# A change to a kernel

A Trainium2 kernel in raw Bass. Each change is traced through the code before it is run; then its result is given, and at the end why.

## The inputs

From the reference program:

~~~python
kernel_name = 'mk_gnn_resnorm_d2_gnn_r8_31c97c'
~~~

The reference program's inputs, by name, type and shape:

~~~text
x: float32 [12500, 64]
src: int32 [400000]
dst: int32 [400000]
edge_attr_64: float32 [400000, 64]
L0_gnn_u: float32 [16, 64]
L0_gnn_W1: float32 [128, 64]
L0_gnn_b1: float32 [64]
L0_gnn_g1: float32 [64]
L0_gnn_be1: float32 [64]
L0_gnn_W2: float32 [128, 64]
L0_gnn_b2: float32 [64]
L0_gnn_g2: float32 [64]
L0_gnn_be2: float32 [64]
L1_gnn_W: float32 [64, 64]
L1_gnn_b: float32 [64]
L1_gnn_eps: float32 []
~~~

## The kernel

This version passes the check below. Parts that the changes do not touch are left out, as marked.

~~~python
import concourse.bass as bass
from concourse import mybir
from contextlib import ExitStack
class Chain:
    def __init__(self, engine, sem, base=0):
        self.engine, self.sem, self.base, self.n = engine, sem, base, 0
    def link(self, instruction):
        self.n += 1
        instruction.then_inc(self.sem, 1)
        self.engine.wait_ge(self.sem, self.base + self.n)
def reuse(engine, sem, n):
    if not (isinstance(n, int) and n == 0):
        engine.wait_ge(sem, n)
def at(k, each, offset):
    return k * each + offset
def wait_at(engine, sem, k, each, offset):
    if not isinstance(k, int) or k * each + offset > 0:
        engine.wait_ge(sem, k * each + offset)
# ... lines 19 to 25 left out
def gnn_kernel(nc, x, src, dst, edge, W1, b1, g1, be1, W2, b2, g2, be2, W3, b3, eps1, out):
# ... lines 27 to 31 left out
    AX = mybir.AxisListType.X
    ds = bass.ds
    P = 128
    NODES, D = x.shape
    EDGES = edge.shape[0]
    EPS = 1e-5
    TG = 5
    EG = TG * P
    S = 5
    G = EDGES // EG
    SB = G // S
    WIN = 48
    NW = -(-NODES // WIN)
    HC = TG * D
    NP = 125
# ... lines 47 to 49 left out
    PT = S * CT
# ... lines 51 to 53 left out
    BODY = 4 * S
# ... lines 55 to 71 left out
    with ctx:
# ... lines 73 to 75 left out
        def sem(name):
            in_use.append(nc.alloc_semaphore(name))
            return in_use[-1]
# ... lines 79 to 87 left out
        gathered_x = [ctx.enter_context(nc.semaphore(f"gathered_x{s}")) for s in range(2 * S)]
        gathered_x1 = [ctx.enter_context(nc.semaphore(f"gathered_x1{s}")) for s in range(2 * S)]
        gathered_general = ctx.enter_context(nc.semaphore("gathered_general"))
        table = sb(ctx, "table", [P, NODES + WIN])
# ... lines 92 to 97 left out
        ident = sb(ctx, "ident", [P, P])
        halves = sb(ctx, "halves", [P, P])
        window = sb(ctx, "window", [P, WIN])
# ... lines 101 to 117 left out
        PS = ctx.enter_context(nc.psum_tensor("PS", [P, 8, 512], fp32))
# ... lines 119 to 135 left out
        def load_windows(dve, i):
            dve.load(window_regs, base_row[0:1, ds(i, 1), 0:S].rearrange("o a q -> o (a q)"))
        def windows_of_turn(dve):
            return [dve.snap(reg, min_val=0, max_val=NODES - 1) for reg in window_regs]
        def index_tiles(rows):
            return rows[:, :].bitcast(fp32).rearrange("sb (q p j) -> sb q j p", q=S, j=TG)
        def turn_indices(pe, n, q, tiles, put):
            for j in range(TG):
                to = banks(2 * (n % 2), 2, P, TG * P)[:, j * P:j * P + SB]
                last = nc.tensor.transpose(to, tiles[:, q, j, :], ident[0:SB, 0:SB])
            last.then_inc(put, 1)
# ... lines 147 to 155 left out
        with ExitStack() as here:
# ... lines 157 to 162 left out
            with ExitStack() as prep:
                src_rows = sb(prep, "src_rows", [SB, S * EG], int32)
                iota_i = sb(prep, "iota_i", [P, WIN], int32)
# ... lines 166 to 173 left out
                with nc.Block() as block:
# ... lines 175 to 191 left out
                    def _(pool):
                        nc.gpsimd.memset(ident[:, :], 0.0).then_inc(s_zero, 1)
                        pool.wait_ge(s_zero, 1)
                        nc.gpsimd.affine_select(out=ident[:, :], in_=ident[:, :], compare_op=ALU.not_equal,
# ... lines 196 to 201 left out
                        nc.gpsimd.iota(iota_i[:, :], pattern=[[1, WIN]], base=0,
# ... lines 203 to 231 left out
            RING = 2 * S
            Z = sb(here, "Z", [P, RING, TG, 2 * D])
# ... lines 234 to 241 left out
            hot = sb(here, "hot_a", [P, 5, 2, TG, WIN], bf16)
# ... lines 243 to 254 left out
            e_loaded = [sem(f"e_loaded{r}") for r in range(RING)]
            gathered = gathered_x
# ... lines 257 to 269 left out
            with nc.Block() as block:
                @block.sync
                def _(sp):
                    def body(k, slots):
                        for s in range(slots):
                            wait_at(sp, rows_done, k, BODY, s + 1 - RING)
                            sp.dma_start(Z[:, s % RING, :, D:2 * D], edge_v[at(k, BODY, s)]).then_inc(e_loaded[s % RING], 16)
# ... lines 277 to 279 left out
                def _(pool):
                    for g in range(G):
                        r = g % RING
                        if g >= RING:
                            pool.wait_ge(rows_done, g + 1 - RING)
                            carry_wait(pool)
                        for j in range(TG):
# ... lines 287 to 290 left out
                            ).then_inc(gathered[r], 16)
                @block.tensor
                def _(pe):
# ... lines 294 to 299 left out
                    for c in range(0, G, 512):
                        n = min(512, G - c)
                        last = nc.tensor.matmul(PS[:, 4 + c // 512, 0:n], ones_row[:, :],
                                                base_f[0:1, c:c + n], start=True, stop=True)
                    last.then_inc(base_put, 1)
                    pe.wait_ge(s_w, 16 * WEIGHTS)
                    nc.tensor.transpose(PS[:, 6, 0:D], W3_sb[:, :, :].rearrange("o a i -> o (a i)"),
                                        ident[0:D, 0:D]).then_inc(w3_put, 1)
# ... lines 308 to 311 left out
                    def turn_rows(k, s):
                        r = s % RING
                        wait_at(pe, zt_taken, k, BODY, s - 1)
                        pe.wait_ge(e_loaded[r], at(k, 32, 16 * (s // RING) + 16))
                        pe.wait_ge(gathered[r], at(k, 32 * TG, 16 * TG * (s // RING) + 16 * TG))
                        for j in range(TG):
                            last = nc.tensor.transpose(banks(2 * (s % 2), 2, P, EG)[:, j * P:(j + 1) * P],
                                                       Z[:, r, j, :], ident[:, :])
                        last.then_inc(rows_done, 1)
                    def dense(k, s, alone):
                        q, ab = s // 2, s % 2
                        bank = 4 + 2 * (q % 2)
                        pe.wait_ge(zt_taken, at(k, BODY, s + 1))
                        if ab == 0:
                            wait_at(pe, h_ready, k, 10, q - 1)
                        for c in range(2):
                            nc.tensor.matmul(PS[ab * D:(ab + 1) * D, bank + c, 0:HC], W1_sb[:, :],
                                             ZT[:, s % 2, c * HC:(c + 1) * HC], start=True, stop=True)
                        if alone:
                            nc.tensor.matmul(PS[D:P, bank, 0:HC], W1_sb[:, :], ZT[:, s % 2, HC:2 * HC],
                                             start=True, stop=True)
                        pe.wait_ge(hot_ready, at(k, BODY, s + 1))
                        for j in range(TG):
                            last = nc.tensor.matmul(PS[0:D, bank + ab, HC:HC + WIN], ones_bf[:, :],
                                                    hot[:, q % 5, ab, j, :], start=(j == 0), stop=(j == TG - 1))
                        last.then_inc(dense_done, 1)
# ... lines 338 to 353 left out
                def _(act):
                    def store(k, q):
                        act.wait_ge(h_ready, at(k, 10, q + 1))
                        act.dma_start(h_dram[ds(at(k, BODY, 2 * q), 2)].rearrange("g f c -> (g f) c"),
                                      h_ring[:, q % 5, :]).then_inc(h_stored[q % 5], 16)
                    def body(k, slots):
                        for s in range(slots):
                            act.wait_ge(rows_done, at(k, BODY, s + 1))
                            wait_at(act, dense_done, k, BODY, s - 1)
                            act.activation(ZT[:, s % 2, :], banks(2 * (s % 2), 2, P, EG), ACT.Copy).then_inc(zt_taken, 1)
                            if s % 2 == 1 and not (isinstance(k, int) and k == 0 and s == 1):
# ... lines 365 to 374 left out
                def _(dve):
# ... lines 376 to 394 left out
                    chain.link(nc.vector.tensor_scalar(most[:, :], most[:, :], float(WIN - 1), None, ALU.is_gt))
                    chain.link(nc.vector.tensor_scalar(least[:, :], least[:, :], 0.0, None, ALU.is_lt))
                    nc.vector.tensor_tensor(bad[:, :], most[:, :], least[:, :], ALU.add).then_inc(bad_ready, 1)
                    for c in (0, D):
                        last = nc.vector.tensor_tensor(halves[:, c:c + D], ident[:, 0:D], ident[:, D:P], ALU.add)
                    chain.link(last)
# ... lines 401 to 407 left out
                    def one_hot(k, s):
                        wait_at(dve, dense_done, k, BODY, s + 1 - 10)
                        nc.vector.tensor_tensor(
                            hot[:, s // 2 % 5, s % 2, :, :], window[:, :].unsqueeze(1).to_broadcast([P, TG, WIN]),
                            rel5[:, ds(at(k, BODY, s), 1), :].rearrange("p g t -> p (g t)").unsqueeze(2)
                            .to_broadcast([P, TG, WIN]), ALU.is_equal).then_inc(hot_ready, 1)
                    def count(k, s, firsts):
                        wait_at(dve, count_added, k, BODY, s)
                        nc.vector.tensor_tensor(table[0:D, ds(firsts[s % S], WIN)], table[0:D, ds(firsts[s % S], WIN)],
                                                PS[0:D, 4 + s % 4, HC:HC + WIN], ALU.add).then_inc(count_added, 1)
                    def pair(k, q, firsts):
                        bank = 4 + 2 * (q % 2)
                        dve.wait_ge(dense_done, at(k, BODY, 2 * q + 2))
                        for c in range(2):
                            nc.vector.bn_stats(stats[:, ds(at(k, 120, 12 * q + 6 * c), 6)],
                                               PS[:, bank + c, 0:HC]).then_inc(stats_done, 1)
                        for s in (2 * q, 2 * q + 1):
                            count(k, s, firsts[s // S])
                        wait_at(dve, h_stored[q % 5], k, 32, 16 * (q // 5))
                        nc.vector.tensor_scalar(h_ring[:, q % 5, :].rearrange("p (c e) -> p c e", c=2),
                                                PS[:, bank:bank + 2, 0:HC], b1c[:, :], None,
                                                ALU.add).then_inc(h_ready, 1)
                    def body(k, slots):
                        firsts = {}
                        for q in range(slots // 2):
                            for t in range(-(-2 * q // S), (2 * q + 1) // S + 1):
                                firsts[t] = load_pair_windows(dve, at(k, 4, t), t % 2)
                            one_hot(k, 2 * q + 2)
                            pair(k, q, firsts)
                            if 2 * q + 3 < slots or slots == BODY:
                                one_hot(k, 2 * q + 3)
                        if slots < BODY:
# ... lines 440 to 442 left out
                            nc.vector.bn_stats(stats[:, 6 * (G - 1):6 * G], PS[:, bank, 0:HC]).then_inc(stats_done, 1)
                            count(k, 2 * q, firsts[0])
                            dve.wait_ge(h_stored[q % 5], 32 * k)
                            nc.vector.tensor_scalar(h_ring[0:D, q % 5, :].rearrange("p (c e) -> p c e", c=2),
                                                    PS[0:D, bank:bank + 2, 0:HC], b1c[0:D, :], None,
                                                    ALU.add).then_inc(h_ready, 1)
                    one_hot(0, 0)
                    one_hot(0, 1)
# ... lines 451 to 458 left out
                    nc.vector.tensor_tensor(var[:, :], moments[:, 1:2], off[:, :], ALU.add).then_inc(var_in, 1)
# ... lines 460 to 464 left out
                    chain.link(nc.vector.tensor_tensor(mean[:, :], mean[:, :], b1c[:, :], ALU.add))
# ... lines 466 to 468 left out
        def pass_b(here):
            hT = sb(here, "hT", [P, 5, EG])
            mT = sb(here, "mT", [P, 5, EG])
            msg = sb(here, "msg", [P, 5, TG, 2, D])
            hot = sb(here, "hot", [P, 5, 2, TG, WIN])
# ... lines 474 to 480 left out
            added = sem("added")
# ... lines 482 to 485 left out
            with nc.Block() as block:
                @block.sync
                def _(sp):
                    def body(k, slots):
                        for q in range(slots // 2):
                            wait_at(sp, silu_done, k, 10, q + 1 - 5)
                            sp.dma_start(hT[:, q % 5, :], h_dram[ds(at(k, BODY, 2 * q), 2)].rearrange("g f c -> (g f) c")
# ... lines 493 to 497 left out
                def _(act):
                    def silu(k, q, parts):
                        act.wait_ge(h_loaded[q % 5], at(k, 32, 16 * (q // 5) + 16))
# ... lines 501 to 503 left out
                    def take(k, q, slots):
                        act.wait_ge(turned, at(k, 10, q + 1))
                        wait_at(act, summed, k, 10, q + 1 - 5)
                        act.activation(msg[:, q % 5, DVE_TILES:TG, 0:slots, :], turned_rows(q, 1)[:, :, 0:slots, :],
# ... lines 508 to 517 left out
                def _(pe):
                    def turn_rows(k, q, parts):
                        pe.wait_ge(silu_done, at(k, 10, q + 1))
                        wait_at(pe, rows_dve, k, 10, q - 1)
                        wait_at(pe, rows_act, k, 10, q - 1)
                        for j in range(TG):
                            by_act = int(j >= DVE_TILES)
                            n = j - by_act * DVE_TILES
                            last = nc.tensor.transpose(PS[:, 2 * (q % 2) + by_act, n * P:n * P + parts],
                                                       mT[0:parts, q % 5, j * P:(j + 1) * P], ident[0:parts, 0:parts])
                        last.then_inc(turned, 1)
                    def segment_sum(k, q, slots):
                        for j in range(TG):
                            last = nc.tensor.matmul(
                                PS[0:slots * D, 4 + 2 * (q % 2), 0:slots * WIN].rearrange("p (a w) -> p a w", a=slots),
                                msg[:, q % 5, j, 0:slots, :].rearrange("p a c -> p (a c)"),
                                hot[:, q % 5, 0:slots, j, :], start=(j == 0), stop=(j == TG - 1))
                        last.then_inc(summed, 1)
                    def body(k, slots):
                        for q in range(slots // 2):
                            turn_rows(k, q + 1, D if slots < BODY and q + 1 == slots // 2 else P)
                            pe.wait_ge(rows_dve, at(k, 10, q + 1))
                            pe.wait_ge(rows_act, at(k, 10, q + 1))
                            pe.wait_ge(hot_ready, at(k, 10, q + 1))
                            wait_at(pe, added, k, BODY, 2 * q - 2)
                            segment_sum(k, q, 2)
                        if slots < BODY:
# ... lines 545 to 547 left out
                            pe.wait_ge(added, 2 * PAIRS - 2)
# ... lines 549 to 552 left out
                def _(dve):
                    def one_hot(k, q, slots):
                        wait_at(dve, summed, k, 10, q + 1 - 5)
                        nc.vector.tensor_tensor(
                            hot[:, q % 5, 0:slots, :, :].rearrange("p g t w -> p (g t) w"),
                            window[:, :].unsqueeze(1).to_broadcast([P, slots * TG, WIN]),
                            rel5[:, ds(at(k, BODY, 2 * q), slots), :].rearrange("p g t -> p (g t)").unsqueeze(2)
                            .to_broadcast([P, slots * TG, WIN]), ALU.is_equal).then_inc(hot_ready, 1)
                    def take(k, q, slots):
                        dve.wait_ge(turned, at(k, 10, q + 1))
                        wait_at(dve, summed, k, 10, q + 1 - 5)
                        nc.vector.tensor_copy(msg[:, q % 5, 0:DVE_TILES, 0:slots, :],
                                              turned_rows(q, 0)[:, :, 0:slots, :]).then_inc(rows_dve, 1)
                    def add(k, s, firsts):
                        dve.wait_ge(summed, at(k, 10, s // 2 + 1))
                        wait_at(dve, added, k, BODY, s)
                        first = firsts[s // S][s % S]
                        own = PS[s % 2 * D:(s % 2 + 1) * D, 4 + s % 4 // 2 * 2, s % 2 * WIN:(s % 2 + 1) * WIN]
                        nc.vector.tensor_tensor(table[D:P, ds(first, WIN)], table[D:P, ds(first, WIN)], own,
                                                ALU.add).then_inc(added, 1)
                    def body(k, slots):
                        firsts = {} if isinstance(k, int) and k == 0 else {-1: pair_windows(dve, 1)}
                        for q in range(slots // 2):
                            one_hot(k, q + 1, 1 if slots < BODY and q + 1 == slots // 2 else 2)
                            take(k, q, 2)
                            for s in (2 * q - 2, 2 * q - 1):
                                if s >= 0 and s % S == 0:
                                    firsts[s // S] = load_pair_windows(dve, at(k, 4, s // S), s // S % 2)
                                if s >= 0 or -1 in firsts:
                                    add(k, s, firsts)
                        if slots < BODY:
                            q = slots // 2
                            take(k, q, 1)
                            for s in (2 * q - 2, 2 * q - 1, 2 * q):
                                add(k, s, firsts)
                    one_hot(0, 0, 2)
# ... lines 589 to 591 left out
        def outside(dve, chain, cur, rel, base, parts):
            one = cur[:, 1, :]
            chain.link(nc.vector.tensor_scalar(cur[:, 0, :], rel, 0.0, None, ALU.is_lt))
            chain.link(nc.vector.tensor_scalar(one, rel, float(WIN - 1), None, ALU.is_gt))
            chain.link(nc.vector.tensor_tensor(cur[:, 0, :], cur[:, 0, :], one, ALU.add))
            chain.link(nc.vector.tensor_scalar(one, rel, base, 1.0, ALU.add, ALU.add))
            chain.link(nc.vector.tensor_tensor(cur[:, 0, :], cur[:, 0, :], one, ALU.mult))
            chain.link(nc.vector.tensor_scalar(cur[:, 0, :], cur[:, 0, :], -1.0, None, ALU.add))
        with ExitStack() as here:
            h_slot = sb(here, "h_slot", [D, EG])
            silu_slot = sb(here, "silu_slot", [D, EG])
            msg = sb(here, "msg_g", [P, TG, 2 * D])
            hot = sb(here, "hot_g", [P, TG, WIN])
# ... lines 605 to 608 left out
            msg_ready = sem("gb_msg_ready")
            hot_ready = sem("gb_hot_ready")
            summed = sem("gb_summed")
            added = sem("gb_added")
# ... lines 613 to 615 left out
            with nc.Block() as block:
# ... lines 617 to 632 left out
                def _(pe):
                    with pe.If(pe.value_load(flag[0:1, 0:1], min_val=0, max_val=1) > 0):
# ... lines 635 to 637 left out
                        with pe.Fori(0, G) as g:
                            pe.wait_ge(silu_done, g + 2)
                            pe.wait_ge(msg_ready, g + 1)
                            carry_wait(pe)
                            for j in range(TG):
                                last = nc.tensor.transpose(PS[:, 2, j * D:(j + 1) * D],
                                                           silu_slot[:, j * P:(j + 1) * P], ident[0:D, 0:D])
                            last.then_inc(turned, 1)
                            pe.wait_ge(msg_ready, g + 2)
                            carry_wait(pe)
                            with pe.Fori(0, NW) as w:
                                pe.wait_ge(hot_ready, g * NW + w + 1)
                                pe.wait_ge(added, g * NW + w + 1)
                                for j in range(TG):
                                    last = nc.tensor.matmul(PS[:, 1, 0:WIN], msg[:, j, :], hot[:, j, :],
                                                            start=(j == 0), stop=(j == TG - 1))
                                last.then_inc(summed, 1)
                @block.vector
                def _(dve):
                    with dve.If(dve.value_load(flag[0:1, 0:1], min_val=0, max_val=1) > 0):
                        nc.vector.memset(msg[:, :, 0:D], 1.0).then_inc(ones_set, 1)
                        dve.sem_inc(added, 1)
                        dve.sem_inc(moved_on, 1)
                        dve.sem_inc(msg_ready, 1)
                        with dve.Fori(0, G) as g:
                            chain = Chain(dve, gb_chain, g * 6)
                            dve.wait_ge(turned, g + 2)
                            nc.vector.tensor_copy(msg[:, :, D:2 * D],
                                                  PS[:, 2, 0:HC].rearrange("p (t c) -> p t c", c=D)
                                                  ).then_inc(msg_ready, 1)
# ... lines 668 to 671 left out
                            with dve.Fori(0, NW) as w:
                                dve.wait_ge(summed, g * NW + w + 1)
                                dve.wait_ge(moved_on, g * NW + w + 1)
                                nc.vector.tensor_tensor(
                                    hot[:, :, :], window[:, :].unsqueeze(1).to_broadcast([P, TG, WIN]),
                                    cur[:, 0, :].unsqueeze(2).to_broadcast([P, TG, WIN]),
                                    ALU.is_equal).then_inc(hot_ready, 1)
                                dve.wait_ge(hot_ready, g * NW + w + 1)
                                nc.vector.tensor_scalar(cur[:, 0, :], cur[:, 0, :], -float(WIN), None,
                                                        ALU.add).then_inc(moved_on, 1)
                                dve.wait_ge(summed, g * NW + w + 2)
                                dve.wait_ge(added, g * NW + w + 1)
                                nc.vector.tensor_tensor(table[:, ds(w * WIN, WIN)], table[:, ds(w * WIN, WIN)],
                                                        PS[:, 1, 0:WIN], ALU.add).then_inc(added, 1)
# ... lines 686 to 689 left out
        def norm_vector(dve, turned, sm, square, mean, var):
# ... lines 691 to 694 left out
            def turn(i):
# ... lines 696 to 698 left out
                nc.vector.tensor_tensor(z, z, banks(0, 3, NP, PT * D).rearrange("p (t c) -> p t c", c=D),
                                        ALU.add).then_inc(sm["z_ready"], 1)
# ... lines 701 to 706 left out
                if not isinstance(i, int):
# ... lines 708 to 731 left out
        def norm_turn_back(pe, i, s, sm, act_ring, act_ready, act_turned):
# ... lines 733 to 736 left out
            for t in range(CT):
                n = s * CT + t
                last = nc.tensor.transpose(banks(0, 3, NP, PT * D)[:, n * D:(n + 1) * D],
                                           act_ring[:, s, t * NP:(t + 1) * NP], ident[0:D, 0:D])
            last.then_inc(act_turned[s], 1)
        clear_semaphores()
        with ExitStack() as here:
            QUARTER = NODES // 4
# ... lines 745 to 782 left out
            def x1_tiles(half, s, a, b):
                return x1_halves[half][:, s * CT + a:s * CT + b, :]
# ... lines 785 to 788 left out
            with nc.Block() as block:
                @block.sync
                def _(sp):
# ... lines 792 to 799 left out
                    def turn(i, half, n):
                        for s in range(S):
                            sp.wait_ge(x1_ready[s], i + 1)
                            sp.dma_start(x1_v[:, ds((i * S + s) * (CT * D), CT * D)],
                                         x1_tiles(half, s, 0, CT).rearrange("p t c -> p (t c)")
                                         ).then_inc(x1_stored[half][s], 16)
# ... lines 806 to 811 left out
                def _(pool):
# ... lines 813 to 822 left out
                    sums = table[D:P, 3 * QUARTER:NODES]
                    pool.wait_ge(shares_in[3], 16)
                    nc.gpsimd.tensor_tensor(sums, sums, shares[D:P, 3, :], ALU.mult).then_inc(last_mean_done, 1)
# ... lines 826 to 828 left out
                def _(pe):
                    def turn(i):
                        for s in range(S):
# ... lines 832 to 834 left out
                            for u in range(2):
                                last = nc.tensor.transpose(PS[:, s, u * NP:(u + 1) * NP],
                                                           x_ring[:, s, 2 * u:2 * u + 2, :].rearrange("p t c -> p (t c)"),
                                                           ident[0:NP, 0:NP])
                            last.then_inc(x_turned[s], 1)
# ... lines 840 to 846 left out
                    def turn(i):
                        for s in range(S):
                            if not isinstance(i, int):
# ... lines 850 to 864 left out
                    def turn(i, half, n):
                        for s in range(S):
# ... lines 867 to 869 left out
                            for u in range(2):
                                last = nc.tensor.transpose(PS[:, s, u * NP:(u + 1) * NP],
                                                           x1_tiles(half, s, 2 * u, 2 * u + 2)
                                                           .rearrange("p t c -> p (t c)"), ident[0:NP, 0:NP])
                            last.then_inc(x1_turned[s], 1)
# ... lines 875 to 884 left out
                                act.activation(x_rows(i, s, odd), x_put(s, odd), ACT.Copy).then_inc(xT_ready[s], 1)
                    turn(0)
                    with act.Fori(1, PIECES) as i:
                        turn(i)
                    def turn(i):
                        for s in range(S):
                            act.wait_ge(h2_put, i * S + s + 1)
                            carry_wait(act)
                            act.activation(table_t[0:D, ds((i * S + s) * CT, CT), :],
                                           PS[0:D, s, 0:CN].rearrange("f (t p) -> f t p", t=CT),
                                           ACT.Identity, bias=b2c[:, :]).then_inc(h2_ready, 1)
                    turn(0)
                    with act.Fori(1, PIECES) as i:
                        turn(i)
                    act.wait_ge(var2_in, 1)
                    act.activation(root[:, :], moments[:, 1:2], ACT.Sqrt, bias=epsP[0:D, :]).then_inc(root2, 1)
                    act.wait_ge(bn2_ready, 1)
                    def silu(i):
                        for s in range(S):
                            reuse(act, act_turned[s], i)
                            carry_wait(act)
                            act.activation(act_ring[:, s, :].rearrange("f (t p) -> f t p", t=CT),
                                           table_t[0:D, ds((i * S + s) * CT, CT), :], ACT.Silu,
                                           bias=shift2[:, :], scale=scale2[:, :]).then_inc(act_ready[s], 1)
                    norm_act(act, norm_n, square, var_z, silu)
                    def turn(i):
                        for s in range(S):
                            act.wait_ge(x1_turned[s], i + 1)
                            carry_wait(act)
                            for odd in range(1 if s in ODD_BY_DVE else 2):
                                act.activation(x_rows(i, s, odd), x_put(s, odd), ACT.Identity,
                                               scale=eps1c[odd * D:(odd + 1) * D, :]).then_inc(x1T_ready[s], 1)
                    turn(0)
                    with act.Fori(1, PIECES) as i:
                        turn(i)
                @block.vector
                def _(dve):
                    chain = Chain(dve, count_chain)
                    nc.vector.tensor_scalar(eps1c[:, :], eps_c[:, :], 1.0, None, ALU.add)
                    dve.wait_ge(counts_in, 16)
                    chain.link(nc.vector.tensor_scalar(counts[:, :], counts[:, :], 1.0, None, ALU.max))
                    nc.vector.reciprocal(counts[:, :], counts[:, :]).then_inc(shares_made, 1)
                    for n in range(3):
                        sums = table[D:P, n * QUARTER:(n + 1) * QUARTER]
                        dve.wait_ge(shares_in[n], 16)
                        nc.vector.tensor_tensor(sums, sums, shares[D:P, n, :], ALU.mult).then_inc(means_done, 1)
                    def turn(i):
                        for s in range(S):
                            k = i * S + s
                            dve.wait_ge(h2_ready, k + 1)
                            nc.vector.bn_stats(stats[:, ds(k * 6, 6)], table_t[0:D, ds(k * CT, CT), :]
                                               ).then_inc(h2_stats, 1)
                    turn(0)
                    with dve.Fori(1, PIECES) as i:
                        turn(i)
                    dve.wait_ge(h2_stats, CHUNKS)
                    nc.vector.bn_aggr(moments[:, :], stats[:, :]).then_inc(var2_in, 1)
                    dve.wait_ge(root2, 1)
                    chain = Chain(dve, n_chain)
                    chain.link(nc.vector.reciprocal(root[:, :], root[:, :]))
                    chain.link(nc.vector.tensor_tensor(scale2[:, :], root[:, :], g2c[:, :], ALU.mult))
                    chain.link(nc.vector.tensor_tensor(root[:, :], moments[:, 0:1], scale2[:, :], ALU.mult))
                    nc.vector.tensor_tensor(shift2[:, :], be2c[:, :], root[:, :], ALU.subtract).then_inc(bn2_ready, 1)
                    norm_vector(dve, act_turned, norm_n, square, mean_z, var_z)
                    def turn(i, half, n):
                        for s in range(S):
                            tiles = ds((i * S + s) * CT, CT)
                            if not isinstance(i, int) or i >= 2:
                                dve.wait_ge(x1_turned[s], i - 1)
                                dve.wait_ge(x1_stored[half][s], n * 16)
                            nc.vector.tensor_tensor(x1_tiles(half, s, 0, CT), x3[:, tiles, :],
                                                    var_z[:, tiles].unsqueeze(2).to_broadcast([NP, CT, D]),
                                                    ALU.mult).then_inc(x1_ready[s], 1)
                            if s - 2 in ODD_BY_DVE:
                                dve.wait_ge(x1_turned[s - 2], i + 1)
                                nc.vector.tensor_scalar(x_rows(i, s - 2, 1), x_put(s - 2, 1), eps1c[D:P, :], None,
                                                        ALU.mult).then_inc(x1T_ready[s - 2], 1)
                    turn(0, 0, 0)
                    turn(1, 1, 0)
                    loop_halves(dve, 2, PIECES, turn)
# ... lines 965 to 989 stand in the diff
                            load(k, s)
                            if isinstance(k, int) and k == 0 and s == RING - 1:
                                sp.dma_start(x_nodes[:, :], x1_v).then_inc(x1_kept, 16)
                    all_bodies(sp, body)
                    sp.wait_ge(x1_kept, 16)
                @block.gpsimd
                def _(pool):
# ... lines 997 to 1003 stand in the diff
                            nc.gpsimd.indirect_dma_start(
                                out=X[:, r, j, :], out_offset=None, in_=x1_dram,
                                in_offset=bass.IndirectOffsetOnAxis(ap=src_idx[:, n:n + 1], axis=0)
# ... lines 1007 to 1044 stand in the diff
                def _(dve):
                    def one_hot(k, s):
                        wait_at(dve, summed, k, BODY, s + 1 - RING)
                        nc.vector.tensor_tensor(
# ... lines 1049 to 1069 stand in the diff
            X = sb(here, "X_g", [P, TG, D])
            msg = sb(here, "msg_h", [P, TG, D])
            hot = sb(here, "hot_h", [P, TG, WIN])
            cur = sb(here, "cur_h", [P, 2, TG])
            e_in = sem("gc_e_in")
            idx_in = sem("gc_idx_in")
            rows_in = gathered_general
            sum_in = sem("gc_sum_in")
            msg_ready = sem("gc_msg_ready")
            hot_ready = sem("gc_hot_ready")
            summed = sem("gc_summed")
            added = sem("gc_added")
            moved_on = sem("gc_moved_on")
            gc_chain = sem("gc_chain")
            with nc.Block() as block:
                @block.sync
                def _(sp):
                    with sp.If(sp.value_load(flag[0:1, 0:1], min_val=0, max_val=1) > 0):
                        with sp.Fori(0, G) as g:
                            sp.wait_ge(msg_ready, g + 1)
                            sp.dma_start(E[:, :, :], edge_v[g]).then_inc(e_in, 16)
                @block.gpsimd
                def _(pool):
                    with pool.If(pool.value_load(flag[0:1, 0:1], min_val=0, max_val=1) > 0):
                        with pool.Fori(0, G) as g:
                            pool.wait_ge(idx_in, g + 1)
                            carry_wait(pool)
                            for j in range(TG):
                                nc.gpsimd.indirect_dma_start(
                                    out=X[:, j, :], out_offset=None, in_=x1_dram,
                                    in_offset=bass.IndirectOffsetOnAxis(ap=idx_ring[:, 0, j:j + 1], axis=0)
                                ).then_inc(rows_in, 16)
                @block.scalar
                def _(act):
                    with act.If(act.value_load(flag[0:1, 0:1], min_val=0, max_val=1) > 0):
                        act.sem_inc(msg_ready, 1)
                        with act.Fori(0, G) as g:
                            act.wait_ge(sum_in, g + 1)
                            act.wait_ge(added, g * NW + 1)
                            act.activation(msg[:, :, :], E[:, :, :], ACT.Relu).then_inc(msg_ready, 1)
                @block.tensor
                def _(pe):
                    with pe.If(pe.value_load(flag[0:1, 0:1], min_val=0, max_val=1) > 0):
                        pe.sem_inc(summed, 1)
                        with pe.Fori(0, G) as g:
                            pe.wait_ge(msg_ready, g + 2)
                            carry_wait(pe)
                            with pe.Fori(0, NW) as w:
                                pe.wait_ge(hot_ready, g * NW + w + 1)
                                pe.wait_ge(added, g * NW + w + 1)
                                for j in range(TG):
                                    last = nc.tensor.matmul(PS[D:P, 1, 0:WIN], msg[:, j, :], hot[:, j, :],
                                                            start=(j == 0), stop=(j == TG - 1))
                                last.then_inc(summed, 1)
                @block.vector
                def _(dve):
                    with dve.If(dve.value_load(flag[0:1, 0:1], min_val=0, max_val=1) > 0):
                        dve.sem_inc(added, 1)
                        dve.sem_inc(moved_on, 1)
                        with dve.Fori(0, G) as g:
                            nc.vector.tensor_copy(idx_ring[:, 0, :], src_idx[:, ds(g * TG, TG)]).then_inc(idx_in, 1)
                            dve.wait_ge(e_in, g * 16 + 16)
                            dve.wait_ge(rows_in, g * (16 * TG) + 16 * TG)
                            nc.vector.tensor_tensor(E[:, :, :], X[:, :, :], E[:, :, :], ALU.add).then_inc(sum_in, 1)
                            chain = Chain(dve, gc_chain, g * 6)
                            dve.wait_ge(moved_on, g * NW + 1)
                            outside(dve, chain, cur, rel5[:, ds(g, 1), :].rearrange("p a t -> p (a t)"),
                                    base_all[:, ds(g, 1)], P)
                            carry_wait(dve)
                            with dve.Fori(0, NW) as w:
                                dve.wait_ge(summed, g * NW + w + 1)
                                dve.wait_ge(moved_on, g * NW + w + 1)
                                nc.vector.tensor_tensor(
                                    hot[:, :, :], window[:, :].unsqueeze(1).to_broadcast([P, TG, WIN]),
                                    cur[:, 0, :].unsqueeze(2).to_broadcast([P, TG, WIN]),
                                    ALU.is_equal).then_inc(hot_ready, 1)
                                dve.wait_ge(hot_ready, g * NW + w + 1)
                                nc.vector.tensor_scalar(cur[:, 0, :], cur[:, 0, :], -float(WIN), None,
                                                        ALU.add).then_inc(moved_on, 1)
                                dve.wait_ge(summed, g * NW + w + 2)
                                dve.wait_ge(added, g * NW + w + 1)
                                nc.vector.tensor_tensor(table[D:P, ds(w * WIN, WIN)], table[D:P, ds(w * WIN, WIN)],
                                                        PS[D:P, 1, 0:WIN], ALU.add).then_inc(added, 1)
# ... lines 1153 to 1233 left out
~~~

## The check

Each version is built for the chip and then run in the instruction-level simulator with its race detector on. The run must end, and the outputs must be finite and agree with the reference within bounds. A version can fail by a data race, a semaphore race, a deadlock, NaN or inf, wrong values, a read of memory that it has not written, or a refusal by the build. The simulator fills memory that was never written with NaN and refuses most reads of bytes that still belong to an earlier tile. The race detector takes semaphore waits and drains, with what follows from them, as order. Queue order serves between TensorE's matmuls and transposes, except in the row-tile case below; on another engine it does not order a compute instruction's write after an earlier compute instruction's read, whatever the distance. It also counts as data races, when nothing orders them, two engines on one PSUM bank and 32-partition quadrant, reads included; two matmuls from different row tiles of one tiling mode into one bank and quadrant; and two Pool instructions in which different Q7 cores both read or both write the same 16 partitions, the cores being counted from each operand's start partition. A wait on an engine's compute instruction covers its earlier compute instructions. Most reads of SBUF or PSUM bytes last written under another tensor's name are refused, padding included.

## Change 1, to the kernel above

~~~diff
--- before.py
+++ after.py
@@ -965,25 +965,27 @@
         clear_semaphores()
         with ExitStack() as here:
             RING = 2 * S
+            SUMS = 2 * S
             E = sb(here, "E", [P, RING, TG, D])
             X = sb(here, "X", [P, RING, TG, D])
-            AHEAD = 3
-            SUMS = 4
             msg = sb(here, "msg_c", [P, RING, TG, D])
             hot = sb(here, "hot_c", [P, RING, TG, WIN])
             e_loaded = [sem(f"c_e_loaded{r}") for r in range(RING)]
             gathered = gathered_x1
-            sum_put = sem("sum_put")
+            rows_added = sem("rows_added")
             hot_ready = sem("c_hot_ready")
             msg_ready = sem("c_msg_ready")
             summed = sem("c_summed")
             added = sem("c_added")
             x1_kept = sem("x1_kept")
+            def sums(s):
+                side = s // S % 2 * WIN
+                return PS[D:P, s % S, side:side + WIN]
             with nc.Block() as block:
                 @block.sync
                 def _(sp):
                     def load(k, s):
-                        wait_at(sp, sum_put, k, BODY, s + 1 - RING)
+                        wait_at(sp, msg_ready, k, BODY, s + 1 - RING)
                         sp.dma_start(E[:, s % RING, :, :], edge_v[at(k, BODY, s)]).then_inc(e_loaded[s % RING], 16)
                     def body(k, slots):
                         for s in range(slots):
@@ -997,7 +999,7 @@
                     for g in range(G):
                         r = g % RING
                         if g >= RING:
-                            pool.wait_ge(sum_put, g + 1 - RING)
+                            pool.wait_ge(rows_added, g + 1 - RING)
                             carry_wait(pool)
                         for j in range(TG):
                             n = g * TG + j
@@ -1007,38 +1009,25 @@
                             ).then_inc(gathered[r], 16)
                 @block.tensor
                 def _(pe):
-                    def edge_sum(k, s):
-                        r = s % RING
-                        wait_at(pe, msg_ready, k, BODY, s + 1 - SUMS)
-                        pe.wait_ge(e_loaded[r], at(k, 32, 16 * (s // RING) + 16))
-                        nc.tensor.matmul(PS[:, s % SUMS, 0:HC], ident[:, :], E[:, r, :, :].rearrange("p t c -> p (t c)"),
-                                         start=True, stop=False)
-                        pe.wait_ge(gathered[r], at(k, 32 * TG, 16 * TG * (s // RING) + 16 * TG))
-                        nc.tensor.matmul(PS[:, s % SUMS, 0:HC], ident[:, :], X[:, r, :, :].rearrange("p t c -> p (t c)"),
-                                         start=False, stop=True).then_inc(sum_put, 1)
                     def segment_sum(k, s):
                         pe.wait_ge(hot_ready, at(k, BODY, s + 1))
                         pe.wait_ge(msg_ready, at(k, BODY, s + 1))
                         wait_at(pe, added, k, BODY, s + 1 - SUMS)
                         for j in range(TG):
-                            last = nc.tensor.matmul(PS[D:P, SUMS + s % SUMS, 0:WIN], msg[:, s % RING, j, :], hot[:, s % RING, j, :],
+                            last = nc.tensor.matmul(sums(s), msg[:, s % RING, j, :], hot[:, s % RING, j, :],
                                                     start=(j == 0), stop=(j == TG - 1))
                         last.then_inc(summed, 1)
                     def body(k, slots):
                         for s in range(slots):
-                            if not (slots < BODY and s + AHEAD >= slots):
-                                edge_sum(k, s + AHEAD)
                             segment_sum(k, s)
-                    for s in range(AHEAD):
-                        edge_sum(0, s)
                     all_bodies(pe, body)
                 @block.scalar
                 def _(act):
                     def body(k, slots):
                         for s in range(slots):
-                            act.wait_ge(sum_put, at(k, BODY, s + 1))
+                            act.wait_ge(rows_added, at(k, BODY, s + 1))
                             wait_at(act, summed, k, BODY, s + 1 - RING)
-                            act.activation(msg[:, s % RING, :, :].rearrange("p t c -> p (t c)"), PS[:, s % SUMS, 0:HC],
+                            act.activation(msg[:, s % RING, :, :], E[:, s % RING, :, :],
                                            ACT.Relu).then_inc(msg_ready, 1)
                     all_bodies(act, body)
                 @block.vector
@@ -1049,21 +1038,31 @@
                             hot[:, s % RING, :, :], window[:, :].unsqueeze(1).to_broadcast([P, TG, WIN]),
                             rel5[:, ds(at(k, BODY, s), 1), :].rearrange("p a t -> p (a t)").unsqueeze(2)
                             .to_broadcast([P, TG, WIN]), ALU.is_equal).then_inc(hot_ready, 1)
+                    def add_rows(k, s):
+                        r = s % RING
+                        dve.wait_ge(e_loaded[r], at(k, 32, 16 * (s // RING) + 16))
+                        dve.wait_ge(gathered[r], at(k, 32 * TG, 16 * TG * (s // RING) + 16 * TG))
+                        nc.vector.tensor_tensor(E[:, r, :, :], X[:, r, :, :], E[:, r, :, :],
+                                                ALU.add).then_inc(rows_added, 1)
                     def add(k, s, first):
                         dve.wait_ge(summed, at(k, BODY, s + 1))
                         wait_at(dve, added, k, BODY, s)
                         nc.vector.tensor_tensor(table[D:P, ds(first, WIN)], table[D:P, ds(first, WIN)],
-                                                PS[D:P, SUMS + s % SUMS, 0:WIN], ALU.add).then_inc(added, 1)
+                                                sums(s), ALU.add).then_inc(added, 1)
                     def body(k, slots):
                         for s in range(slots):
-                            if s % S == 0:
-                                load_windows(dve, at(k, 4, s // S))
+                            if s % S == 0 and not (isinstance(k, int) and k == 0 and s == 0):
+                                load_windows(dve, at(k, 4, s // S - 1))
                                 firsts = windows_of_turn(dve)
-                            if not (slots < BODY and s + AHEAD >= slots):
-                                one_hot(k, s + AHEAD)
-                            add(k, s, firsts[s % S])
-                    for s in range(AHEAD):
-                        one_hot(0, s)
+                            one_hot(k, s)
+                            add_rows(k, s)
+                            if s >= S or not (isinstance(k, int) and k == 0):
+                                add(k, s - S, firsts[s % S])
+                        if slots < BODY:
+                            load_windows(dve, at(k, 4, 0))
+                            firsts = windows_of_turn(dve)
+                            for s in range(slots):
+                                add(k, s, firsts[s])
                     all_bodies(dve, body)
         with ExitStack() as here:
             E = sb(here, "E_g", [P, TG, D])
~~~

### Trace

1. The diff, hunk by hunk.
   - Setup: `SUMS` goes from 4 to `2 * S`, `AHEAD` goes, `sum_put` becomes `rows_added`, and a helper `sums(s)` maps a slot to PSUM bank `s % S`, columns 0 or `WIN`, partitions D:P.
   - Sync: `load` waits on `msg_ready` instead of `sum_put`.
   - Pool: the gather into `X` waits on `rows_added`.
   - Tensor: `edge_sum` goes, with its waits on `msg_ready`, `e_loaded` and `gathered`; `segment_sum` writes `sums(s)`.
   - Scalar: Relu reads `E` from SBUF after `rows_added`.
   - Vector: new `add_rows` writes `E` in place; `add` reads `sums(s)`, runs S slots late, and gets a tail.

2. Constants. S = 5, so RING = SUMS = 10 and BODY = 20; WIN = 48. `NODES, D = x.shape` and x is [12500, 64], so D = 64, HC = 320. `sums(0)` is bank 0, columns 0:48; `sums(4)` is bank 4, 0:48; `sums(5)` is bank 0, 48:96; `sums(9)` is bank 4, 48:96; `sums(10)` is bank 0, 0:48 again. A group fits its 2 KiB bank. Two slots five apart now share one bank and the quadrants of partitions 64 to 127.

3. Does the load of `E` overwrite live data? Load s = 10 goes to slot 0 after `msg_ready` >= 1. Relu 0 waited `rows_added` >= 1, which needs `add_rows(0)` to have finished. Both earlier users of slot 0 are therefore complete. At s = 20 (k = 1, s = 0) the value is 20 + 1 - 10 = 11, naming Relu 10. The new wait closes this.

4. Does the gather overwrite `X` too early? g = 10 waits `rows_added` >= 1, and `add_rows` is the only reader of X slot 0. Its data wait is 16 * 5 = 80 per trip on `gathered[r]`, with five DMAs of 16 each; for s = 10 it asks 160, and for k = 1, s = 0 it asks 160 * 2 - 80 or `at(1, 160, 80)` = 240, the third use of slot 0. That matches uses at 0, 10 and 20. `e_loaded` gives 16, 32, 48 in the same way. Closed by arithmetic.

5. Is `add_rows` legal, and ordered with its neighbours? Both inputs are SBUF tensors of [P, TG, D] starting at partition 0, the output has the dtype and place of the second input. `E` is written by the load under that name, `X` by the gather. One element maps onto itself, so the in-place form reads what it then replaces. The instruction before it, `one_hot(s)`, writes `hot`; the one after, `add(s-5)`, touches `table` and PSUM. Neither shares bytes with it.

6. Relu and the msg ring. Relu s waits `rows_added` >= s + 1 and `summed` >= s - 9, so msg slot 0 is rewritten at s = 10 only after segment sum 0. `one_hot(10)` has the same `summed` >= 1. The removed `edge_sum` took with it the PE's own waits on `e_loaded` and `gathered`; PE now sees that data only through `msg_ready`. Nothing is left uncovered there.

7. Window registers and the tail. In k = 0, turn 0 loads nothing and adds nothing; at s = 5, `load_windows(0)` serves adds 0 to 4. At s = 10 it loads row 1 for adds 5 to 9. For symbolic k at s = 0 it loads 4k - 1 for the preceding body's slots 15 to 19; `sums(-5)` is bank 0, side (-1 % 2) * 48 = 48, the same as slot 15 (15 // 5 = 3, odd). The tail indexes `firsts[s]` with s up to `slots - 1`, which works for five slots; the first pass also uses only `firsts[0]` for its last odd slot. `all_bodies` is left out, so the trip counts rest on those lines.

8. Can the pipeline stop? Slot 5 on Vector: `one_hot(5)` has no wait, `add_rows(5)` needs DMA only, `add(0)` needs `summed` >= 1. Segment sum 0 needs `hot_ready` 1 and `msg_ready` 1, both produced before. Segment sum 10 asks `added` >= 1, produced at Vector slot 5. No cycle shows.

9. Are the PSUM bytes and banks ordered? For bytes: segment sum s waits `added` >= s - 9, so `sums(10)` replaces `sums(0)` only after `add(0)`. For the bank the question is different: what orders segment sum 5 (bank 0, columns 48:96) with `add(0)` (bank 0, columns 0:48)? The Trainium skill's PSUM page states that a PE write and a VectorE read in one bank and quadrant collide even at disjoint columns.

   PE at s = 5 waits:
   - `hot_ready` >= 6, incremented by `one_hot(5)`;
   - `msg_ready` >= 6, incremented by Relu 5, which follows `add_rows(5)`;
   - `added` with 5 + 1 - 10 = -4, so `wait_at` emits nothing.

   On Vector the order at s = 5 is `one_hot(5)`, `add_rows(5)`, `add(0)`. All that PE waits for lies before `add(0)`. In the other direction `add(0)` waits only `summed` >= 1 and `added` >= 0, so not for segment sum 5. Neither instruction is behind the other.

10. Middle trip, k = 1, s = 7: segment sum 27 writes bank 2 after `added` >= 18, so after add 17. `add(22)` reads bank 2 and runs after `add_rows(27)`; it needs `summed` >= 23. Again unordered. In the tail the shape persists: for tail slot 0 the add of slot -5 shares bank 0 with segment sum 0 of the tail. The old code gave each of four slots its own bank and waited `added` for the same bank's add, so the exclusion left with the hunk.

11. `has_written` across the shared bank: segment sum 5's first matmul clears the bank's bits, but group 0 has ended in PE order, so its data stays. Accumulation values are unharmed; PE program order closes that.

12. Weighing. Buffers, semaphore values, windows and progress hold. The fault is bank sharing between segment sum s and `add(s - 5)` on partitions 64 to 127, first met at slot 5 and unordered on every schedule. The detector counts two engines on one bank and quadrant without order as a data race, so the run should be refused there, ahead of any wrong value.

Verdict before the run: it fails with a data race (chance of passing: 4 in 100).

### Result

The version failed with a data race.

~~~text
PsumBankConflict: PSUM bank conflict (core 0): PE WRITE(PS) and the earlier DVE READ(PS) both use PSUM bank 0, partitions 64-95, and nothing orders them: the earlier instruction is DVE instruction #3599 and engine PE is only synchronized with DVE instructions through #3598.
Prior Instruction I-27718 : DVE TensorTensor out=[dt.float32@table_set:R[DVE_tmp_27723][[12548, 64], [1, 48]]] in=[dt.float32@table_set:R[DVE_tmp_27723][[12548, 64], [1, 48]], dt.float32@PS_set+262144:[[4096, 64], [1, 48]]] op=AluOpType.add  update:S[c_added]++1
Current Instruction I-27106 :  PE Matmult wait:S[c_msg_ready]>=6 out=[dt.float32@PS_set+262192:[[4096, 64], [1, 48]]] in=[dt.float32@hot_c_set+1200:[[2400, 128], [1, 48]], dt.float32@msg_c_set+1600:[[3200, 128], [1, 64]]] start_tensor_calc=True stop_tensor_calc=False tile_size=(128, 64) tile_position=(0, 64) 
~~~

## Trying a fix

Step 9 found it. DVE #3599 is `add(0)`, reading bank 0 at offset 262144; the PE write at 262192, 48 columns on, is segment sum 5. Its waits reach only #3598, `add_rows(5)`. `SUMS = 2 * S` counts column slots; the added wait must count five banks.

~~~diff
--- before.py
+++ after.py
@@ -966,5 +966,5 @@
         with ExitStack() as here:
             RING = 2 * S
-            SUMS = 2 * S
+            SUMS = S
             E = sb(here, "E", [P, RING, TG, D])
             X = sb(here, "X", [P, RING, TG, D])
~~~

Segment sum s now waits for `added` >= s - 4, so `add(s - 5)` has left the shared bank; at k = 1, s = 0 this asks 16, add 15. Vector issues that add after `add_rows(s)`, and it needs only segment sum s - 5, so no cycle arises. The tail's adds follow the same order. Remaining risk is a later hidden fault around the left-out `all_bodies` or the tail's window indices; no memory is added. Chance of passing: 90 in 100.

The patched version passed the check.

The run confirms that the wait on `add(s - 5)` clears the conflict and that progress holds; the patched version was not run on a chip. It cures the fault but gives up the ten-slot PSUM ring: segment sum s can no longer precede `add(s - 5)`. "it needs only segment sum s - 5" is false: `add` also waits for `added` >= s - 5.

## Why change 1 failed

The deciding rule is one engine at a time on a PSUM bank and 32-partition quadrant, columns ignored; it comes from the Trainium skill's PSUM page. The kernel before the change put its segment sums in banks 4 to 7 and waited for `added` >= s - 3, which covered the last add on that bank. On a chip, the PSUM page measures an overlap of this pair as `PSUM_COLLISION` with wrong reads; this kernel was not run there.

The trace in hindsight. Steps 9 and 10 decided it, and both hold: the empty wait at slot 5, and the same gap in the middle trip, recounted as `added` >= 18 for slots 27 and 22. Step 7 left the trip counts to the unseen `all_bodies`; the finding does not need them. The patched version keeps the ring waits, the in-place `add_rows`, the delayed adds and the tail, so the doubts of steps 3 to 8 are settled for the check. Its groups s and s - 5 still share a bank, so step 11's cleared bits still arise, now after the earlier result has been read.

To carry over. When a change packs two live PSUM results into one bank by columns, check that every access by one engine to either result is ordered against every access by another engine to the other result, or that the two results lie in different 32-partition quadrants.
